# A change to a kernel

A Trainium2 kernel in raw Bass. Each change is traced through the code before it is run; then its result is given, and at the end why.

## The inputs

The reference program's inputs, by name, type and shape:

~~~text
x: float32 [2, 512, 128]
ctx_1024: float32 [2, 154, 128]
L0_xattn_sa_ln_g: float32 [128]
L0_xattn_sa_ln_b: float32 [128]
L0_xattn_sa_in_w: float32 [384, 128]
L0_xattn_sa_in_b: float32 [384]
L0_xattn_sa_out_w: float32 [128, 128]
L0_xattn_sa_out_b: float32 [128]
L0_xattn_ca_q_ln_g: float32 [128]
L0_xattn_ca_q_ln_b: float32 [128]
L0_xattn_ca_kv_ln_g: float32 [128]
L0_xattn_ca_kv_ln_b: float32 [128]
L0_xattn_ca_in_w: float32 [384, 128]
L0_xattn_ca_in_b: float32 [384]
L0_xattn_ca_out_w: float32 [128, 128]
L0_xattn_ca_out_b: float32 [128]
L0_xattn_moe_ln_g: float32 [128]
L0_xattn_moe_ln_b: float32 [128]
L0_xattn_router_w: float32 [8, 128]
L0_xattn_router_b: float32 [8]
L0_xattn_e_fc1_w: float32 [8, 512, 128]
L0_xattn_e_fc1_b: float32 [8, 512]
L0_xattn_e_fc2_w: float32 [8, 128, 512]
L0_xattn_e_fc2_b: float32 [8, 128]
~~~

## The kernel

This version passes the check below. Parts that the changes do not touch are left out, as marked.

~~~python
from contextlib import ExitStack
import concourse.bass as bass
from concourse import mybir
F32 = mybir.dt.float32
BF16 = mybir.dt.bfloat16
ALU = mybir.AluOpType
ACT = mybir.ActivationFunctionType
AX = mybir.AxisListType
P = 128
B, S, D = 2, 512, 128
T = 154
H, DH = 16, 8
E, FF = 8, 512
EPS = 1e-5
QT = S // P
FC = FF // P
TB = T - P
TP = 160
G = H // 4
SCALE = float(DH) ** -0.5
Q_PARTS = (0, 0, 1, 1, 0, 2)
K_PARTS = (0, 1, 0, 1, 2, 0)
SELF_MAX_ROW = DH * len(Q_PARTS)
CROSS_MAX_ROW = SELF_MAX_ROW + 3
(C_SA_G, C_SA_B, C_CQ_G, C_CQ_B, C_KV_G, C_KV_B, C_MO_G, C_MO_B,
 C_SA_BQ, C_SA_BK, C_SA_BV, C_CA_BQ, C_CA_BK, C_CA_BV) = range(14)
C_FC1_B = 14
C_ROUTER = C_FC1_B + E * FC
N_COLS = C_ROUTER + E
R_SA_OUT, R_CA_OUT, R_ROUTER = 0, D, 2 * D
N_ROWS = 2 * D + E
SELF_UNITS = B * H * 2
LEAD = 12
SELF_MAX = B * H * QT
CROSS_MAX = B * G * 8
def make_plan():
    plan = []
    add = plan.append
    def maxima(lo, n):
        for i in range(lo, lo + n):
            add(("max", i))
    plan.extend([("ln", 0), ("hat", 0), ("hT", 0), ("k", 0), ("q", 0), ("v", 0)])
    maxima(0, 16)
    add(("neg", 0))
    maxima(16, 1)
    add(("mT", 0))
    maxima(17, 2 * LEAD - 17)
    beside = {0: [("ln", 1)], 2: [("hat", 1)], 4: [("hT", 1)], 5: [("ctx_ln",)], 6: [("q", 1)], 8: [("k", 1)],
              9: [("ctx_hat",)], 10: [("v", 1)], 12: [("ctx_T",)], 15: [("ctx_k",)], 17: [("ctx_vA",)],
              19: [("ctx_vB",)], 33: [("load_fc1",)],
              40: [("osT", 0)], 42: [("proj", 0)], 43: [("ln", 2)], 44: [("hat", 2)], 46: [("hT", 2)],
              48: [("q", 2)], 57: [("neg", 8)], 58: [("mT", 8)], 61: [("neg", 9)], 62: [("mT", 9)],
              63: [("load_fc2",)]}
    for u in range(SELF_UNITS):
        n = 2 * (u + LEAD)
        if n < SELF_MAX:
            maxima(n, 2)
        elif u >= 54:
            maxima(SELF_MAX + 2 * (u - 54), 2 if u < 62 else 0)
        add(("scores", u))
        if u % 8 == 3 and u + 5 < SELF_UNITS:
            add(("neg", (u + 5) // 8))
        if u % 8 == 5 and u + 3 < SELF_UNITS:
            add(("mT", (u + 3) // 8))
        if u % 4 == 3 and u >= 7:
            add(("pv", u // 4 - 1))
        if u % 8 == 6 and u >= 14:
            add(("oT", u // 8 - 1))
        plan.extend(beside.get(u, []))
    def cross(v):
        add(("scores", SELF_UNITS + v))
    add(("pv", 15))
    maxima(SELF_MAX + 16, 4)
    cross(0)
    add(("oT", 7))
    maxima(SELF_MAX + 20, 4)
    cross(1)
    add(("neg", 10))
    add(("osT", 1))
    cross(2)
    add(("mT", 10))
    add(("proj", 1))
    add(("ln", 3))
    maxima(SELF_MAX + 24, 4)
    cross(3)
    add(("hat", 3))
    add(("pv", 16))
    maxima(SELF_MAX + 28, 4)
    add(("hT", 3))
    add(("neg", 11))
    cross(4)
    add(("q", 3))
    cross(5)
    add(("oT", 8))
    add(("mT", 11))
    add(("pv", 17))
    cross(6)
    cross(7)
    cross(8)
    add(("oT", 9))
    add(("pv", 18))
    cross(9)
    cross(10)
    cross(11)
    add(("pv", 19))
    add(("oT", 10))
    maxima(SELF_MAX + 32, 4)
    add(("oT", 11))
    maxima(SELF_MAX + 36, 4)
    add(("neg", 12))
    add(("osT", 2))
    maxima(SELF_MAX + 40, 2)
    add(("mT", 12))
    maxima(SELF_MAX + 42, 6)
    add(("proj", 2))
    add(("ln", 4))
    add(("neg", 13))
    add(("mT", 13))
    add(("hat", 4))
    maxima(SELF_MAX + 48, 4)
    cross(12)
    cross(13)
    cross(14)
    add(("hT", 4))
    maxima(SELF_MAX + 52, 4)
    add(("neg", 14))
    cross(15)
    add(("pv", 20))
    add(("router", 0))
    add(("mT", 14))
    cross(16)
    cross(17)
    add(("oT", 12))
    add(("gates", 0))
    last = SELF_UNITS + 3 * 6
    after_fc1 = {0: [("gT", 0), ("pv", 21)], 1: [("b2", 0), ("oT", 13)], 2: [("mT", 15), ("pv", 22)],
                 3: [("scores", last + 3), ("scores", last + 4), ("scores", last + 5), ("oT", 14)],
                 4: [("pv", 23)], 5: [("oT", 15)], 6: [("proj", 3), ("ln", 5)], 7: [("hT", 5)],
                 8: [("gates", 1)], 9: [("b2", 1)]}
    after_fc2 = {0: [("scores", last)], 1: [("scores", last + 1), ("scores", last + 2), ("neg", 15)],
                 5: [("osT", 3)], 6: [("hat", 5)], 7: [("router", 1)], 8: [("gT", 1)]}
    for n in range(B * E):
        add(("fc1", n))
        plan.extend(after_fc1.get(n, []))
        if n < 2:
            maxima(SELF_MAX + 56 + 4 * n, 4)
        if n:
            add(("fc2", n - 1))
        if n == E:
            add(("store", 0))
        plan.extend(after_fc2.get(n, []))
    add(("fc2", B * E - 1))
    add(("store", 1))
    return plan
PLAN = make_plan()
MISC_KINDS = ("hT", "q", "k", "v", "ctx_T", "ctx_k", "ctx_vA", "ctx_vB", "mT", "oT", "osT", "proj", "router", "gT", "b2")
MISC_USE = {step: n for n, step in enumerate(s for s in PLAN if s[0] in MISC_KINDS and s != ("k", 0))}
def pieces_of(u):
    if u < SELF_UNITS:
        return range(2 * u, 2 * u + 2)
    c, i = (u - SELF_UNITS) // 3, (u - SELF_UNITS) % 3
    first = 2 * SELF_UNITS + 5 * c + 2 * i
    return range(first, first + (2 if i < 2 else 1))
def probs_slot(m):
    if m < 2 * SELF_UNITS:
        return m % 16
    return (8 * ((m - 2 * SELF_UNITS) // 5) + (m - 2 * SELF_UNITS) % 5) % 16
def quad(m):
    return m // 8 if m < 2 * SELF_UNITS else SELF_UNITS // 4 + (m - 2 * SELF_UNITS) // 5
def last_piece(q):
    return 8 * q + 7 if q < SELF_UNITS // 4 else 2 * SELF_UNITS + 5 * (q - SELF_UNITS // 4) + 4
def last_max(g):
    return 16 * g + 15 if g < 8 else SELF_MAX + 8 * (g - 8) + 7
def number_banks():
    s_ring, m_ring = {}, {}
    for kind, n in (step for step in PLAN if len(step) == 2):
        if kind == "scores":
            for m in pieces_of(n):
                s_ring["scores", m] = len(s_ring)
        elif kind == "fc1":
            for c in range(FC):
                s_ring["fc1", FC * n + c] = len(s_ring)
        elif kind in ("max", "fc2"):
            m_ring[kind, n] = len(m_ring)
    return s_ring, m_ring
S_RING, M_RING = number_banks()
def group_of(w):
    return w // 8 if w < SELF_UNITS else 8 + (w - SELF_UNITS) // 3
def build(nc, x, ctx_in, w_in, w_out, cols, rows, fc1_w, fc2_w, fc2_b, out):
    ctx = ExitStack()
    with ctx:
        def sb(name, shape, dt=F32):
            return ctx.enter_context(nc.sbuf_tensor(name, shape, dt))
        def sem(name):
            return ctx.enter_context(nc.semaphore(name))
# ... lines 196 to 209 left out
        fc1_sb = k_tile[:, 0].bitcast(F32).rearrange("p (e a) n -> p e (a n)", e=E)
        fc2_sb = k_tile[:, 1].bitcast(F32).rearrange("p (e a) n -> p e (a n)", e=E) \
# ... lines 212 to 214 left out
        hidden = v_aug[:, :, :, :, :].rearrange("p b c h w -> p (b c) (h w)")
# ... lines 216 to 236 left out
        hT = sb("hT", [P, 2, S])
        ctxT = sb("ctxT", [P, B * T])
        o_raw = sb("o_raw", [P, 2, S])
        o_rden = sb("o_rden", [P, QT, 4])
        o_tok = sb("o_tok", [P, 2, QT, H, DH])
        oT = sb("oT", [P, S])
# ... lines 243 to 256 left out
        ps_s = ctx.enter_context(nc.psum_tensor("ps_s", [P, 3, 512], F32))
        ps_m = ctx.enter_context(nc.psum_tensor("ps_m", [P, 3, 512], F32))
        ps_o = ctx.enter_context(nc.psum_tensor("ps_o", [P, 512], F32))
        ps_x = ctx.enter_context(nc.psum_tensor("ps_x", [P, 512], F32))
        x_loaded = [sem(f"x_loaded{b}") for b in range(B)]
        ctx_loaded, w_in_loaded, w_out_loaded = sem("ctx_loaded"), sem("w_in_loaded"), sem("w_out_loaded")
        cols_loaded, rows_loaded = sem("cols_loaded"), sem("rows_loaded")
        fc1_loaded, fc2_loaded, fc2_b_loaded = sem("fc1_loaded"), sem("fc2_loaded"), sem("fc2_b_loaded")
        zero_ready = sem("zero_ready")
        ident_ready, ones_ready, lower_ready = sem("ident_ready"), sem("ones_ready"), sem("lower_ready")
        tiles_cleared = [sem(f"tiles_cleared{b}") for b in range(B)]
        ctx_cleared, v_cleared = sem("ctx_cleared"), sem("v_cleared")
        k0_filled = sem("k0_filled")
        key_ones = [sem(f"key_ones{b}") for b in range(B)]
# ... lines 271 to 273 left out
        misc_filled = sem("misc_filled")
# ... lines 275 to 277 left out
        hat_ready = sem("hat_ready")
# ... lines 279 to 287 left out
        m_filled, m_read = sem("m_filled"), sem("m_read")
        neg_split, neg_turned = sem("neg_split"), sem("neg_turned")
        neg_moved = [sem(f"neg_moved{i}") for i in range(2)]
        s_filled, s_read = sem("s_filled"), sem("s_read")
        pv_done, o_copied = sem("pv_done"), sem("o_copied")
        o_normed, oT_ready, mid_ready = sem("o_normed"), sem("oT_ready"), sem("mid_ready")
        logits_shifted, logits_exped, gates_ready = sem("logits_shifted"), sem("logits_exped"), sem("gates_ready")
        gateT_ready, bias_added = sem("gateT_ready"), sem("bias_added")
        combined = sem("combined")
        stored = sem("stored")
        norms = {}
        for step in PLAN:
            if step[0] in ("hat", "ctx_hat"):
                norms[step if step[0] == "hat" else "ctx_hat"] = len(norms)
        def phase_input(p):
            return (x_sb, x_mid, x_out)[p // 2][:, p % 2]
        block = ctx.enter_context(nc.Block())
        def k_on_dve(b):
            return b == 0
        def neg_on_dve(g):
            return g == 0 or g >= 8
        def split_maxima(eng, link, g, waiter):
            if g:
                waiter.wait_ge(misc_filled, MISC_USE[("mT", g - 1)] + 1)
            link(eng.tensor_scalar(neg_full[:, :], row_max[:, g], -1.0, None, ALU.mult))
            link(eng.tensor_copy(neg_part[:, 0], neg_full[:, :]))
            link(eng.tensor_tensor(neg_rest[:, :], neg_full[:, :], neg_part[:, 0], ALU.subtract))
            link(eng.tensor_copy(neg_part[:, 1], neg_rest[:, :]))
            eng.tensor_tensor(neg_part[:, 2], neg_rest[:, :], neg_part[:, 1], ALU.subtract).then_inc(neg_split, 1)
        @block.sync
        def _(sp):
            tokens = x.rearrange("b (t p) d -> b p t d", p=P)
            sp.dma_start(x_sb[:, 0], tokens[0]).then_inc(x_loaded[0], 16)
            sp.dma_start(cols_sb[:, :], cols).then_inc(cols_loaded, 16)
            sp.dma_start(w_in_sb[:, :, :], w_in).then_inc(w_in_loaded, 16)
            sp.dma_start(x_sb[:, 1], tokens[1]).then_inc(x_loaded[1], 16)
            sp.dma_start(ctx_sb[:, :, 0, :], ctx_in[:, 0:P, :].rearrange("b p d -> p b d")).then_inc(ctx_loaded, 16)
            sp.dma_start(ctx_sb[0:TB, :, 1, :], ctx_in[:, P:T, :].rearrange("b p d -> p b d")).then_inc(ctx_loaded, 16)
            sp.dma_start(rows_sb[:, :], rows.partition_broadcast(P)).then_inc(rows_loaded, 16)
            sp.dma_start(w_out_sb[:, :, :], w_out).then_inc(w_out_loaded, 16)
            sp.dma_start(fc2_b_sb[:, :], fc2_b).then_inc(fc2_b_loaded, 16)
            for step in PLAN:
                kind, n = step[0], step[-1]
                if kind == "q":
                    sp.wait_ge(q_low, n + 1)
                    sp.wait_ge(tiles_cleared[n % 2], 2)
                    for r, part in enumerate(Q_PARTS):
                        sp.dma_start(q_tile[DH * r:DH * r + DH, n % 2], q_part[:, part, :]).then_inc(q_moved[n], 16)
                elif kind == "k":
                    sp.wait_ge(ones_ready, 1)
                    for quarter in range(4):
                        sp.dma_start(k_tile[SELF_MAX_ROW:SELF_MAX_ROW + 3, n, 4 * quarter:4 * quarter + 4, :],
                                     ones_row[:, :]).then_inc(key_ones[n], 16)
                    sp.wait_ge(k_low, n + 1)
                    for r, part in enumerate(K_PARTS):
                        sp.dma_start(k_tile[DH * r:DH * r + DH, n], k_part[:, part, :]).then_inc(k_moved[n], 16)
                elif kind == "ctx_k":
                    sp.wait_ge(ctx_cleared, 1)
                    for b in range(B):
                        for half in range(2):
                            sp.dma_start(kc_tile[CROSS_MAX_ROW:CROSS_MAX_ROW + 3, b, 8 * half:8 * half + 8, :],
                                         ones_row[:, 0:8 * TP]).then_inc(ctx_key_ones, 16)
                    sp.wait_ge(k_low, B + 1)
                    for b in range(B):
                        for r, part in enumerate(K_PARTS):
                            sp.dma_start(kc_tile[DH * r:DH * r + DH, b, :, 0:T],
                                         k_part[:, part, b * T:b * T + T]).then_inc(kc_moved, 16)
                elif kind == "mT":
                    sp.wait_ge(neg_turned, n + 1)
                    b, g = n // G % B, n % G
                    row = SELF_MAX_ROW if n < B * G else CROSS_MAX_ROW
                    sp.dma_start(q_tile[row:row + 3, b, 4 * g:4 * g + 4, :],
                                 neg_rows[:, n % 2]).then_inc(neg_moved[n % 2], 16)
                elif kind == "load_fc1":
                    sp.wait_ge(s_filled, S_RING["scores", SELF_UNITS - 1] + 1)
                    sp.dma_start(fc1_sb, fc1_w).then_inc(fc1_loaded, 16)
                elif kind == "load_fc2":
                    sp.wait_ge(s_filled, S_RING["scores", 2 * SELF_UNITS - 1] + 1)
                    sp.dma_start(fc2_sb, fc2_w).then_inc(fc2_loaded, 16)
                elif kind == "store":
                    sp.wait_ge(combined, E * (n + 1))
                    sp.dma_start(out[n].rearrange("(t p) d -> p t d", p=P), x_out[:, n]).then_inc(stored, 16)
            sp.wait_ge(stored, 16 * B)
        @block.gpsimd
        def _(pool):
            steps = [0]
            def link(ins):
                steps[0] += 1
                ins.then_inc(pool_chain, 1)
                pool.wait_ge(pool_chain, steps[0])
# ... lines 378 to 383 left out
            def clear_values(b):
                nc.gpsimd.memset(v_aug[:, b, :, :, DH + 1:], 0.0).then_inc(v_cleared, 1)
                nc.gpsimd.memset(v_aug[:, b, :, :, DH:DH + 1], 1.0).then_inc(v_cleared, 1)
            def clear_first():
                nc.gpsimd.memset(ones_row[:, :], 1.0).then_inc(ones_ready, 1)
                clear_values(0)
# ... lines 390 to 404 left out
            def k_split(n, width, moved):
                pool.wait_ge(k_high, n)
                pool.wait_ge(*moved)
                link(nc.gpsimd.tensor_tensor(k_rest[:, 0:width], k_full[:, 0:width], k_part[:, 0, 0:width], ALU.subtract))
                link(nc.gpsimd.tensor_copy(k_part[:, 1, 0:width], k_rest[:, 0:width]))
                nc.gpsimd.tensor_tensor(k_part[:, 2, 0:width], k_rest[:, 0:width], k_part[:, 1, 0:width],
                                        ALU.subtract).then_inc(k_low, 1)
                pool.wait_ge(k_low, n + 1)
            def inverse_std(out_, var, eps_out, size):
                link(nc.gpsimd.tensor_scalar(eps_out, var, EPS, None, ALU.add))
                return nc.gpsimd.tensor_tensor(out_, eps_out, power[0:size, 0:out_.shape[1]], ALU.pow)
# ... lines 416 to 437 left out
        def _(act):
            def col(c, n=P):
                return cols_sb[0:n, c:c + 1]
# ... lines 441 to 444 left out
            for step in PLAN:
# ... lines 446 to 458 left out
                elif kind == "ctx_k" or kind == "k" and not k_on_dve(n):
                    m, width = (n, S) if kind == "k" else (2, B * T)
                    bias = col(C_SA_BK if kind == "k" else C_CA_BK)
                    act.wait_ge(k_moved[m - 1], 16 * len(K_PARTS))
                    act.wait_ge(k_low, m)
                    nc.scalar.activation(k_part[:, 0, 0:width], ps_x[:, 0:width], ACT.Identity, bias=bias)
                    nc.scalar.activation(k_full[:, 0:width], ps_x[:, 0:width], ACT.Identity, bias=bias) \
                        .then_inc(k_high, 1)
                    act.wait_ge(k_high, m)
                    act.sem_inc(misc_read, 1)
                elif kind == "v":
                    nc.scalar.activation(v_aug[:, n, :, :, 0:DH],
                                         ps_x[:, :].rearrange("p (c h d) -> p c h d", c=QT, d=DH),
                                         ACT.Identity).then_inc(misc_read, 1)
                elif kind == "ctx_T":
                    nc.scalar.activation(ctxT[:, :], ps_x[:, 0:B * T], ACT.Identity, bias=col(C_KV_B),
                                         scale=col(C_KV_G)).then_inc(misc_read, 1)
                elif kind == "ctx_vA":
                    nc.scalar.activation(vc_aug[:, :, :, 0:DH],
                                         ps_x[:, 0:B * D].rearrange("p (b h d) -> p b h d", b=B, d=DH),
                                         ACT.Identity).then_inc(misc_read, 1)
                elif kind == "mT":
                    if n >= 2:
                        act.wait_ge(neg_moved[n % 2], 16 * (n // 2))
                    nc.scalar.activation(neg_rows[:, n % 2], ps_x[0:48, 0:P // 2].bitcast(BF16),
                                         ACT.Identity).then_inc(neg_turned, 1)
                    act.wait_ge(neg_turned, n + 1)
                    act.sem_inc(misc_read, 1)
                elif kind == "scores":
                    for m in pieces_of(n):
                        r = S_RING["scores", m]
                        act.wait_ge(s_filled, r + 1)
                        if quad(m) >= 2:
                            act.wait_ge(pv_done, quad(m) - 1)
                        nc.scalar.activation(probs[:, probs_slot(m)], ps_s[:, r % 3], ACT.Exp,
                                             scale=SCALE).then_inc(s_read, 1)
                elif kind == "pv" and (n >= 16 or n % 2):
                    g = n // 2 if n < 16 else n - 8
                    act.wait_ge(pv_done, n + 1)
                    if g >= 2:
                        act.wait_ge(misc_filled, MISC_USE[("oT", g - 2)] + 1)
                    nc.scalar.activation(o_raw[:, g % 2], ps_o[:, :], ACT.Identity).then_inc(o_copied, 1)
                elif kind == "osT":
                    nc.scalar.activation(oT[:, :], ps_x[:, :], ACT.Identity,
                                         bias=col(C_SA_BV if n < 2 else C_CA_BV)).then_inc(misc_read, 1)
                elif kind == "gates":
                    act.wait_ge(logits_shifted, n + 1)
                    nc.scalar.activation(expd[:, :, :], shifted[:, :, :], ACT.Exp).then_inc(logits_exped, 1)
                elif kind == "gT":
                    nc.scalar.activation(gateT[:, :], ps_x[0:E, :], ACT.Identity).then_inc(misc_read, 1)
                elif kind == "fc1":
                    for c in range(FC):
                        r = S_RING["fc1", FC * n + c]
                        act.wait_ge(s_filled, r + 1)
                        if n >= 2 and c == 0:
                            act.wait_ge(m_filled, M_RING["fc2", n - 2] + 1)
                        nc.scalar.activation(hidden[:, FC * (n % 2) + c], ps_s[:, r % 3], ACT.Gelu,
                                             bias=col(C_FC1_B + FC * (n % E) + c)).then_inc(s_read, 1)
        @block.vector
        def _(dve):
            steps = [0]
            def link(ins):
                steps[0] += 1
                ins.then_inc(dve_chain, 1)
                dve.wait_ge(dve_chain, steps[0])
            nc.vector.memset(zero[:, :], 0.0).then_inc(zero_ready, 1)
            nc.vector.memset(k_tile[:, 0].bitcast(F32), 0.0).then_inc(tiles_cleared[0], 1)
            for step in PLAN:
                kind, n = step[0], step[-1]
                if kind in ("oT", "proj", "router", "b2", "ctx_vB"):
                    dve.wait_ge(misc_filled, MISC_USE[step] + 1)
                if kind == "ln":
                    src = phase_input(n)
                    if n < 2:
                        dve.wait_ge(x_loaded[n], 16)
                    else:
                        dve.wait_ge(mid_ready, n - 1)
                        dve.wait_ge(misc_filled, MISC_USE[("hT", n - 1)] + 1)
                    if n == 1:
                        dve.wait_ge(misc_filled, MISC_USE[("hT", 0)] + 1)
                    for t in range(QT):
                        ins = nc.vector.bn_stats(stats[:, t], src[:, t])
                    link(ins)
                    for t in range(QT):
                        ins = nc.vector.bn_aggr(mean_var[:, t], stats[:, t])
                    ins.then_inc(var_ready, 1)
                elif kind == "hat":
                    src = phase_input(n)
                    dve.wait_ge(rstd_ready, norms["hat", n] + 1)
                    for t in range(QT):
                        ins = nc.vector.tensor_scalar(x_hat[:, t], src[:, t], mean_var[:, t, 0:1], rstd[:, t:t + 1],
                                                      ALU.subtract, ALU.mult)
                    ins.then_inc(hat_ready, 1)
                elif kind == "ctx_ln":
                    dve.wait_ge(ctx_loaded, 32)
                    for c, size in ((0, P), (1, TB)):
                        for b in range(B):
# ... lines 556 to 561 left out
                elif kind == "ctx_hat":
                    dve.wait_ge(rstd_ready, norms["ctx_hat"] + 1)
                    for c, size in ((0, P), (1, TB)):
                        for b in range(B):
# ... lines 566 to 660 left out
                elif kind == "fc2":
                    b, e, r = n // E, n % E, M_RING[step]
                    dve.wait_ge(m_filled, r + 1)
                    if e == 0:
                        dve.wait_ge(misc_read, MISC_USE[("b2", b)] + 1)
                    for t in range(QT):
                        ins = nc.vector.scalar_tensor_tensor(out=x_out[:, b, t], in0=ps_m[:, r % 3, t * D:t * D + D],
                                                             scalar=gate[:, b, t, e:e + 1], in1=x_out[:, b, t],
                                                             op0=ALU.mult, op1=ALU.add)
                    ins.then_inc(combined, 1)
                    dve.wait_ge(combined, n + 1)
                    dve.sem_inc(m_read, 1)
        @block.tensor
        def _(pe):
            pe.wait_ge(ident_ready, 1)
            def transposes(src, cols_of, rows_in=P):
                for t in range(QT):
                    mm = nc.tensor.transpose(ps_x[0:cols_of, t * P:t * P + rows_in], src(t), ident[0:rows_in, 0:rows_in])
                return mm
            for step in PLAN:
                kind, n = step[0], step[-1]
                if step == ("k", 0):
                    pe.wait_ge(w_in_loaded, 16)
                    pe.wait_ge(misc_read, MISC_USE[("hT", 0)] + 1)
                    nc.tensor.matmul(ps_o[:, :], w_in_sb[:, 0, D:2 * D], hT[:, 0], start=True, stop=True) \
                        .then_inc(k0_filled, 1)
                    continue
                if MISC_USE.get(step):
                    pe.wait_ge(misc_read, MISC_USE[step])
                mm = None
                if kind == "hT":
                    pe.wait_ge(hat_ready, n + 1)
                    mm = transposes(lambda t: x_hat[:, t], P)
                elif kind == "q":
                    a = 0 if n < 2 else 1
                    pe.wait_ge(w_in_loaded, 16)
                    pe.wait_ge(misc_read, MISC_USE[("hT", n)] + 1)
                    mm = nc.tensor.matmul(ps_x[:, :], w_in_sb[:, a, 0:D], hT[:, n % 2], start=True, stop=True)
                elif kind == "k":
# ... lines 700 to 751 left out
                elif kind == "scores":
                    g = group_of(n)
                    pe.wait_ge(neg_moved[g % 2], 16 * (g // 2 + 1))
                    for k, m in enumerate(pieces_of(n)):
                        r = S_RING["scores", m]
                        if r >= 3:
                            pe.wait_ge(s_read, r - 2)
                        if n < SELF_UNITS:
                            b, h, c = n // 32, 4 * (n // 8 % G) + n % 4, 2 * (n % 8 // 4) + k
                            mm = nc.tensor.matmul(ps_s[:, r % 3], k_tile[:, b, h, c * P:c * P + P], q_tile[:, b, h],
                                                  start=True, stop=True)
                        else:
# ... lines 764 to 769 left out
                            else:
                                for j in range(4):
                                    mm = nc.tensor.matmul(ps_s[32 * j:32 * j + 32, r % 3], kc_tile[:, b, h0 + j, P:TP],
                                                          q_tile[:, b, h0 + j], start=True, stop=True,
                                                          tile_position=(0, 32 * j))
                        mm.then_inc(s_filled, 1)
                    mm = None
                elif kind == "pv":
                    pe.wait_ge(s_read, S_RING["scores", last_piece(n)] + 1)
                    if n < 16:
                        b, g, half = n // 8, n // 2 % G, n % 2
                        if half == 0 and n:
                            pe.wait_ge(o_copied, n // 2)
                        if n % 8 == 0:
                            pe.wait_ge(misc_read, MISC_USE[("v", b)] + 1)
                            pe.wait_ge(v_cleared, 2 * (b + 1))
                        for k in range(2):
                            for j in range(4):
                                mm = nc.tensor.matmul(ps_o[32 * j:32 * j + 32, :], v_aug[:, b, 2 * half + k, 4 * g + j],
                                                      probs[:, probs_slot(8 * n + 2 * j + k)],
                                                      start=(half == 0 and k == 0), stop=(half == 1 and k == 1),
                                                      tile_position=(0, 32 * j), skip_group_check=True)
                    else:
                        c = n - 16
                        b, g = c // G, c % G
                        pe.wait_ge(o_copied, n - 8)
                        if c == 0:
                            pe.wait_ge(misc_read, MISC_USE[("ctx_vB",)] + 1)
                            pe.wait_ge(ctx_cleared, 7)
                        nc.tensor.matmul(ps_o[:, :], vc_diag[:, b, g].rearrange("p j c -> p (j c)"),
                                         probs[:, probs_slot(2 * SELF_UNITS + 5 * c + 4)],
                                         start=True, stop=False, skip_group_check=True)
                        for j in range(4):
                            mm = nc.tensor.matmul(ps_o[32 * j:32 * j + 32, :], vc_aug[:, b, 4 * g + j],
                                                  probs[:, probs_slot(2 * SELF_UNITS + 5 * c + j)],
                                                  start=False, stop=True, tile_position=(0, 32 * j),
                                                  skip_group_check=True)
                    mm.then_inc(pv_done, 1)
                    mm = None
                elif kind == "oT":
                    pe.wait_ge(o_copied, n + 1)
                    mm = transposes(lambda t: o_raw[:, n % 2, t * P:t * P + P], P)
                elif kind == "osT":
                    pe.wait_ge(o_normed, n + 1)
                    mm = transposes(lambda t: o_tok[:, n % 2, t].rearrange("p h d -> p (h d)"), P)
                elif kind == "proj":
                    pe.wait_ge(w_out_loaded, 16)
                    pe.wait_ge(misc_read, MISC_USE[("osT", n)] + 1)
                    for t in range(QT):
                        mm = nc.tensor.matmul(ps_x[:, t * D:t * D + D], oT[:, t * P:t * P + P], w_out_sb[:, n // 2],
                                              start=True, stop=True)
                elif kind == "router":
                    pe.wait_ge(misc_read, MISC_USE[("hT", 4 + n)] + 1)
                    for t in range(QT):
                        mm = nc.tensor.matmul(ps_x[:, t * E:t * E + E], hT[:, n, t * P:t * P + P],
# ... lines 825 to 828 left out
                elif kind == "b2":
                    pe.wait_ge(fc2_b_loaded, 16)
                    pe.wait_ge(misc_read, MISC_USE[("gT", n)] + 1)
                    for t in range(QT):
                        mm = nc.tensor.matmul(ps_x[:, t * D:t * D + D], gateT[:, t * P:t * P + P], fc2_b_sb[:, :],
                                              start=True, stop=True)
                elif kind == "fc1":
                    b, e = n // E, n % E
                    if n == 0:
                        pe.wait_ge(fc1_loaded, 16)
                    if e == 0:
                        pe.wait_ge(misc_read, MISC_USE[("hT", 4 + b)] + 1)
                    for c in range(FC):
                        r = S_RING["fc1", FC * n + c]
                        pe.wait_ge(s_read, r - 2)
                        nc.tensor.matmul(ps_s[:, r % 3], fc1_sb[:, e, c * P:c * P + P], hT[:, b],
                                         start=True, stop=True).then_inc(s_filled, 1)
                elif kind == "fc2":
                    b, e = n // E, n % E
                    if n == 0:
                        pe.wait_ge(fc2_loaded, 16)
                    r = M_RING[step]
                    pe.wait_ge(s_read, S_RING["fc1", FC * n + FC - 1] + 1)
                    pe.wait_ge(m_read, r - 2)
                    for t in range(QT):
                        for c in range(FC):
                            mm = nc.tensor.matmul(ps_m[:, r % 3, t * D:t * D + D],
                                                  hidden[:, FC * (n % 2) + c, t * P:t * P + P], fc2_sb[:, e, c],
                                                  start=(c == 0), stop=(c == FC - 1))
                    mm.then_inc(m_filled, 1)
                    mm = None
                if mm is not None:
                    mm.then_inc(misc_filled, 1)
def kernel(x, ctx_1024, L0_xattn_sa_ln_g, L0_xattn_sa_ln_b, L0_xattn_sa_in_w, L0_xattn_sa_in_b, L0_xattn_sa_out_w,
           L0_xattn_sa_out_b, L0_xattn_ca_q_ln_g, L0_xattn_ca_q_ln_b, L0_xattn_ca_kv_ln_g, L0_xattn_ca_kv_ln_b,
           L0_xattn_ca_in_w, L0_xattn_ca_in_b, L0_xattn_ca_out_w, L0_xattn_ca_out_b, L0_xattn_moe_ln_g,
# ... lines 865 to 870 left out
    def head_minor(a):
        return np.asarray(a).reshape(H, DH, -1).transpose(1, 0, 2).reshape(D, -1)
    def w_in(a):
        a = np.asarray(a)
        return np.concatenate([head_minor(a[0:D]), head_minor(a[D:2 * D]), a[2 * D:]], axis=0).T
    def b_in(a):
        a = np.asarray(a)
        return [head_minor(a[0:D])[:, 0], head_minor(a[D:2 * D])[:, 0], a[2 * D:]]
# ... lines 879 to 898 left out
    args = [nc.dram_tensor(k, a.shape, mb.dt.from_np(a.dtype), kind="ExternalInput").ap() for k, a in arrays.items()]
    out = nc.dram_tensor("out", (B, S, D), F32, kind="ExternalOutput").ap()
# ... lines 901 to 904 left out
~~~

## The check

Each version is built for the chip and then run in the instruction-level simulator with its race detector on. The run must end, and the outputs must be finite and agree with the reference within bounds. A version can fail by a data race, a semaphore race, a deadlock, NaN or inf, wrong values, a read of memory that it has not written, or a refusal by the build. The simulator fills memory that was never written with NaN and refuses most reads of bytes that still belong to an earlier tile.

## Change 1, to the kernel above

~~~diff
--- before.py
+++ after.py
@@ -33,12 +33,16 @@
 LEAD = 12
 SELF_MAX = B * H * QT
 CROSS_MAX = B * G * 8
+FC2_FIRST = 6
 def make_plan():
     plan = []
     add = plan.append
     def maxima(lo, n):
         for i in range(lo, lo + n):
             add(("max", i))
+    def cross_maxima(g, half=None):
+        lo = SELF_MAX + 8 * (g - 8)
+        maxima(lo + 4 * (half or 0), 8 if half is None else 4)
     plan.extend([("ln", 0), ("hat", 0), ("hT", 0), ("k", 0), ("q", 0), ("v", 0)])
     maxima(0, 16)
     add(("neg", 0))
@@ -48,15 +52,15 @@
     beside = {0: [("ln", 1)], 2: [("hat", 1)], 4: [("hT", 1)], 5: [("ctx_ln",)], 6: [("q", 1)], 8: [("k", 1)],
               9: [("ctx_hat",)], 10: [("v", 1)], 12: [("ctx_T",)], 15: [("ctx_k",)], 17: [("ctx_vA",)],
               19: [("ctx_vB",)], 33: [("load_fc1",)],
-              40: [("osT", 0)], 42: [("proj", 0)], 43: [("ln", 2)], 44: [("hat", 2)], 46: [("hT", 2)],
-              48: [("q", 2)], 57: [("neg", 8)], 58: [("mT", 8)], 61: [("neg", 9)], 62: [("mT", 9)],
-              63: [("load_fc2",)]}
-    for u in range(SELF_UNITS):
+              39: [("osT", 0)], 41: [("proj", 0)], 42: [("ln", 2)], 43: [("hat", 2)], 45: [("hT", 2)],
+              46: [("q", 2)], 53: [("neg", 8)], 54: [("mT", 8)], 55: [("neg", 9)]}
+    first = SELF_UNITS - 8
+    for u in range(first):
         n = 2 * (u + LEAD)
         if n < SELF_MAX:
             maxima(n, 2)
-        elif u >= 54:
-            maxima(SELF_MAX + 2 * (u - 54), 2 if u < 62 else 0)
+        if u >= 51:
+            maxima(SELF_MAX + 4 * (u - 51), 4)
         add(("scores", u))
         if u % 8 == 3 and u + 5 < SELF_UNITS:
             add(("neg", (u + 5) // 8))
@@ -67,94 +71,68 @@
         if u % 8 == 6 and u >= 14:
             add(("oT", u // 8 - 1))
         plan.extend(beside.get(u, []))
-    def cross(v):
+    beside = {0: [("mT", 9)], 1: [("neg", 10), ("pv", 13)], 2: [("mT", 10)], 3: [("neg", 11)],
+              4: [("mT", 11), ("pv", 16), ("oT", 6)], 7: [("pv", 17), ("oT", 8)], 10: [("pv", 18), ("oT", 9)]}
+    for v in range(12):
+        if v < 3:
+            maxima(SELF_MAX + 4 * (v + 5), 4)
         add(("scores", SELF_UNITS + v))
-    add(("pv", 15))
-    maxima(SELF_MAX + 16, 4)
-    cross(0)
-    add(("oT", 7))
-    maxima(SELF_MAX + 20, 4)
-    cross(1)
-    add(("neg", 10))
-    add(("osT", 1))
-    cross(2)
-    add(("mT", 10))
-    add(("proj", 1))
-    add(("ln", 3))
-    maxima(SELF_MAX + 24, 4)
-    cross(3)
-    add(("hat", 3))
-    add(("pv", 16))
-    maxima(SELF_MAX + 28, 4)
-    add(("hT", 3))
-    add(("neg", 11))
-    cross(4)
-    add(("q", 3))
-    cross(5)
-    add(("oT", 8))
-    add(("mT", 11))
-    add(("pv", 17))
-    cross(6)
-    cross(7)
-    cross(8)
-    add(("oT", 9))
-    add(("pv", 18))
-    cross(9)
-    cross(10)
-    cross(11)
-    add(("pv", 19))
-    add(("oT", 10))
-    maxima(SELF_MAX + 32, 4)
-    add(("oT", 11))
-    maxima(SELF_MAX + 36, 4)
-    add(("neg", 12))
-    add(("osT", 2))
-    maxima(SELF_MAX + 40, 2)
-    add(("mT", 12))
-    maxima(SELF_MAX + 42, 6)
-    add(("proj", 2))
-    add(("ln", 4))
-    add(("neg", 13))
-    add(("mT", 13))
-    add(("hat", 4))
-    maxima(SELF_MAX + 48, 4)
-    cross(12)
-    cross(13)
-    cross(14)
-    add(("hT", 4))
-    maxima(SELF_MAX + 52, 4)
-    add(("neg", 14))
-    cross(15)
-    add(("pv", 20))
-    add(("router", 0))
-    add(("mT", 14))
-    cross(16)
-    cross(17)
-    add(("oT", 12))
-    add(("gates", 0))
-    last = SELF_UNITS + 3 * 6
-    after_fc1 = {0: [("gT", 0), ("pv", 21)], 1: [("b2", 0), ("oT", 13)], 2: [("mT", 15), ("pv", 22)],
-                 3: [("scores", last + 3), ("scores", last + 4), ("scores", last + 5), ("oT", 14)],
-                 4: [("pv", 23)], 5: [("oT", 15)], 6: [("proj", 3), ("ln", 5)], 7: [("hT", 5)],
-                 8: [("gates", 1)], 9: [("b2", 1)]}
-    after_fc2 = {0: [("scores", last)], 1: [("scores", last + 1), ("scores", last + 2), ("neg", 15)],
-                 5: [("osT", 3)], 6: [("hat", 5)], 7: [("router", 1)], 8: [("gT", 1)]}
+        plan.extend(beside.get(v, []))
+    beside = {0: [("load_fc2", 0)], 1: [("pv", 19), ("oT", 10)], 3: [("oT", 11)], 4: [("osT", 2)],
+              5: [("proj", 2), ("ln", 4), ("pv", 14)], 6: [("hat", 4)], 7: [("hT", 4), ("load_fc2", 1)]}
+    for i in range(8):
+        add(("scores", first + i))
+        plan.extend(beside.get(i, []))
+    def cross(g, i):
+        return ("scores", SELF_UNITS + 3 * (g - 8) + i)
+    def cmax(g, half):
+        lo = SELF_MAX + 8 * (g - 8) + 4 * half
+        return [("max", i) for i in range(lo, lo + 4)]
+    beside = {
+        0: [("oT", 7), ("gT", 0)],
+        1: [("osT", 1)],
+        2: [("b2", 0)],
+        3: [("proj", 1), ("ln", 3), ("hat", 3)],
+        5: [("hT", 3)],
+        6: [("q", 3)],
+        9: cmax(12, 0), 10: cmax(12, 1), 11: [("neg", 12), *cmax(13, 0)],
+        12: [("mT", 12)],
+        13: [*cmax(13, 1), ("neg", 13)],
+        14: [cross(12, 0), *cmax(14, 0), ("mT", 13)],
+        15: [cross(12, 1), cross(12, 2), *cmax(14, 1), ("neg", 14)],
+        16: [cross(13, 0), ("mT", 14)],
+        17: [("pv", 20), cross(13, 1), cross(13, 2), *cmax(15, 0), *cmax(15, 1), ("neg", 15)],
+        18: [cross(14, 0), ("oT", 12), ("mT", 15)],
+        19: [("pv", 21), cross(14, 1), cross(14, 2)],
+        20: [("oT", 13), cross(15, 0)],
+        21: [("pv", 22), cross(15, 1), cross(15, 2)],
+        22: [("oT", 14)],
+        23: [("pv", 23)],
+        24: [("oT", 15)],
+        25: [("osT", 3)],
+        26: [("proj", 3), ("ln", 5), ("hat", 5)],
+        28: [("hT", 5)],
+        29: [("router", 1), ("gates", 1)],
+        31: [("gT", 1)],
+        33: [("b2", 1)],
+    }
+    portions = []
     for n in range(B * E):
-        add(("fc1", n))
-        plan.extend(after_fc1.get(n, []))
-        if n < 2:
-            maxima(SELF_MAX + 56 + 4 * n, 4)
+        portions += [[("fc1", FC * n), ("fc1", FC * n + 1)], [("fc1", FC * n + 2), ("fc1", FC * n + 3)]]
         if n:
-            add(("fc2", n - 1))
+            portions += [[("fc2_half", n - 1)], [("fc2", n - 1)]]
         if n == E:
-            add(("store", 0))
-        plan.extend(after_fc2.get(n, []))
-    add(("fc2", B * E - 1))
-    add(("store", 1))
+            portions[-1].append(("store", 0))
+    portions += [[("fc2_half", B * E - 1)], [("fc2", B * E - 1), ("store", 1)]]
+    plan.extend([("pv", 15), ("router", 0), ("gates", 0)])
+    for i, portion in enumerate(portions):
+        plan.extend(portion)
+        plan.extend(beside.get(i, []))
     return plan
 PLAN = make_plan()
 MISC_KINDS = ("hT", "q", "k", "v", "ctx_T", "ctx_k", "ctx_vA", "ctx_vB", "mT", "oT", "osT", "proj", "router", "gT", "b2")
 MISC_USE = {step: n for n, step in enumerate(s for s in PLAN if s[0] in MISC_KINDS and s != ("k", 0))}
+ORDER = {step: sum(s[0] == step[0] for s in PLAN[:n]) for n, step in enumerate(PLAN)}
 def pieces_of(u):
     if u < SELF_UNITS:
         return range(2 * u, 2 * u + 2)
@@ -162,9 +140,7 @@
     first = 2 * SELF_UNITS + 5 * c + 2 * i
     return range(first, first + (2 if i < 2 else 1))
 def probs_slot(m):
-    if m < 2 * SELF_UNITS:
-        return m % 16
-    return (8 * ((m - 2 * SELF_UNITS) // 5) + (m - 2 * SELF_UNITS) % 5) % 16
+    return 8 * (ORDER["pv", quad(m)] % 2) + (m % 8 if m < 2 * SELF_UNITS else (m - 2 * SELF_UNITS) % 5)
 def quad(m):
     return m // 8 if m < 2 * SELF_UNITS else SELF_UNITS // 4 + (m - 2 * SELF_UNITS) // 5
 def last_piece(q):
@@ -178,8 +154,7 @@
             for m in pieces_of(n):
                 s_ring["scores", m] = len(s_ring)
         elif kind == "fc1":
-            for c in range(FC):
-                s_ring["fc1", FC * n + c] = len(s_ring)
+            s_ring["fc1", n] = len(s_ring)
         elif kind in ("max", "fc2"):
             m_ring[kind, n] = len(m_ring)
     return s_ring, m_ring
@@ -261,7 +236,8 @@
         x_loaded = [sem(f"x_loaded{b}") for b in range(B)]
         ctx_loaded, w_in_loaded, w_out_loaded = sem("ctx_loaded"), sem("w_in_loaded"), sem("w_out_loaded")
         cols_loaded, rows_loaded = sem("cols_loaded"), sem("rows_loaded")
-        fc1_loaded, fc2_loaded, fc2_b_loaded = sem("fc1_loaded"), sem("fc2_loaded"), sem("fc2_b_loaded")
+        fc1_loaded, fc2_b_loaded = sem("fc1_loaded"), sem("fc2_b_loaded")
+        fc2_loaded = [sem(f"fc2_loaded{i}") for i in range(2)]
         zero_ready = sem("zero_ready")
         ident_ready, ones_ready, lower_ready = sem("ident_ready"), sem("ones_ready"), sem("lower_ready")
         tiles_cleared = [sem(f"tiles_cleared{b}") for b in range(B)]
@@ -299,6 +275,8 @@
         for step in PLAN:
             if step[0] in ("hat", "ctx_hat"):
                 norms[step if step[0] == "hat" else "ctx_hat"] = len(norms)
+        turned = [MISC_USE[step] for step in PLAN if step[0] == "oT"]
+        hats_turned = [MISC_USE[step] for step in PLAN if step[0] == "hT"]
         def phase_input(p):
             return (x_sb, x_mid, x_out)[p // 2][:, p % 2]
         block = ctx.enter_context(nc.Block())
@@ -362,8 +340,9 @@
                     sp.wait_ge(s_filled, S_RING["scores", SELF_UNITS - 1] + 1)
                     sp.dma_start(fc1_sb, fc1_w).then_inc(fc1_loaded, 16)
                 elif kind == "load_fc2":
-                    sp.wait_ge(s_filled, S_RING["scores", 2 * SELF_UNITS - 1] + 1)
-                    sp.dma_start(fc2_sb, fc2_w).then_inc(fc2_loaded, 16)
+                    sp.wait_ge(s_filled, S_RING["scores", 2 * (SELF_UNITS - 8 if n == 0 else SELF_UNITS) - 1] + 1)
+                    experts = slice(0, FC2_FIRST) if n == 0 else slice(FC2_FIRST, E)
+                    sp.dma_start(fc2_sb[:, experts], fc2_w[:, experts]).then_inc(fc2_loaded[n], 16)
                 elif kind == "store":
                     sp.wait_ge(combined, E * (n + 1))
                     sp.dma_start(out[n].rearrange("(t p) d -> p t d", p=P), x_out[:, n]).then_inc(stored, 16)
@@ -488,16 +467,16 @@
                     for m in pieces_of(n):
                         r = S_RING["scores", m]
                         act.wait_ge(s_filled, r + 1)
-                        if quad(m) >= 2:
-                            act.wait_ge(pv_done, quad(m) - 1)
+                        if ORDER["pv", quad(m)] >= 2:
+                            act.wait_ge(pv_done, ORDER["pv", quad(m)] - 1)
                         nc.scalar.activation(probs[:, probs_slot(m)], ps_s[:, r % 3], ACT.Exp,
                                              scale=SCALE).then_inc(s_read, 1)
                 elif kind == "pv" and (n >= 16 or n % 2):
-                    g = n // 2 if n < 16 else n - 8
-                    act.wait_ge(pv_done, n + 1)
-                    if g >= 2:
-                        act.wait_ge(misc_filled, MISC_USE[("oT", g - 2)] + 1)
-                    nc.scalar.activation(o_raw[:, g % 2], ps_o[:, :], ACT.Identity).then_inc(o_copied, 1)
+                    o = ORDER["oT", n // 2 if n < 16 else n - 8]
+                    act.wait_ge(pv_done, ORDER[step] + 1)
+                    if o >= 2:
+                        act.wait_ge(misc_filled, turned[o - 2] + 1)
+                    nc.scalar.activation(o_raw[:, o % 2], ps_o[:, :], ACT.Identity).then_inc(o_copied, 1)
                 elif kind == "osT":
                     nc.scalar.activation(oT[:, :], ps_x[:, :], ACT.Identity,
                                          bias=col(C_SA_BV if n < 2 else C_CA_BV)).then_inc(misc_read, 1)
@@ -507,13 +486,12 @@
                 elif kind == "gT":
                     nc.scalar.activation(gateT[:, :], ps_x[0:E, :], ACT.Identity).then_inc(misc_read, 1)
                 elif kind == "fc1":
-                    for c in range(FC):
-                        r = S_RING["fc1", FC * n + c]
-                        act.wait_ge(s_filled, r + 1)
-                        if n >= 2 and c == 0:
-                            act.wait_ge(m_filled, M_RING["fc2", n - 2] + 1)
-                        nc.scalar.activation(hidden[:, FC * (n % 2) + c], ps_s[:, r % 3], ACT.Gelu,
-                                             bias=col(C_FC1_B + FC * (n % E) + c)).then_inc(s_read, 1)
+                    r = S_RING[step]
+                    act.wait_ge(s_filled, r + 1)
+                    if n >= 2 * FC and n % FC == 0:
+                        act.wait_ge(m_filled, M_RING["fc2", n // FC - 2] + 1)
+                    nc.scalar.activation(hidden[:, n % (2 * FC)], ps_s[:, r % 3], ACT.Gelu,
+                                         bias=col(C_FC1_B + n % (E * FC))).then_inc(s_read, 1)
         @block.vector
         def _(dve):
             steps = [0]
@@ -532,10 +510,9 @@
                     if n < 2:
                         dve.wait_ge(x_loaded[n], 16)
                     else:
-                        dve.wait_ge(mid_ready, n - 1)
-                        dve.wait_ge(misc_filled, MISC_USE[("hT", n - 1)] + 1)
-                    if n == 1:
-                        dve.wait_ge(misc_filled, MISC_USE[("hT", 0)] + 1)
+                        dve.wait_ge(mid_ready, ORDER["proj", n - 2] + 1)
+                    if n:
+                        dve.wait_ge(misc_filled, hats_turned[ORDER[step] - 1] + 1)
                     for t in range(QT):
                         ins = nc.vector.bn_stats(stats[:, t], src[:, t])
                     link(ins)
@@ -689,7 +666,7 @@
                     pe.wait_ge(misc_read, MISC_USE[step])
                 mm = None
                 if kind == "hT":
-                    pe.wait_ge(hat_ready, n + 1)
+                    pe.wait_ge(hat_ready, ORDER[step] + 1)
                     mm = transposes(lambda t: x_hat[:, t], P)
                 elif kind == "q":
                     a = 0 if n < 2 else 1
@@ -779,7 +756,7 @@
                     if n < 16:
                         b, g, half = n // 8, n // 2 % G, n % 2
                         if half == 0 and n:
-                            pe.wait_ge(o_copied, n // 2)
+                            pe.wait_ge(o_copied, ORDER["oT", n // 2])
                         if n % 8 == 0:
                             pe.wait_ge(misc_read, MISC_USE[("v", b)] + 1)
                             pe.wait_ge(v_cleared, 2 * (b + 1))
@@ -792,7 +769,7 @@
                     else:
                         c = n - 16
                         b, g = c // G, c % G
-                        pe.wait_ge(o_copied, n - 8)
+                        pe.wait_ge(o_copied, ORDER["oT", n - 8])
                         if c == 0:
                             pe.wait_ge(misc_read, MISC_USE[("ctx_vB",)] + 1)
                             pe.wait_ge(ctx_cleared, 7)
@@ -807,10 +784,10 @@
                     mm.then_inc(pv_done, 1)
                     mm = None
                 elif kind == "oT":
-                    pe.wait_ge(o_copied, n + 1)
-                    mm = transposes(lambda t: o_raw[:, n % 2, t * P:t * P + P], P)
+                    pe.wait_ge(o_copied, ORDER[step] + 1)
+                    mm = transposes(lambda t: o_raw[:, ORDER[step] % 2, t * P:t * P + P], P)
                 elif kind == "osT":
-                    pe.wait_ge(o_normed, n + 1)
+                    pe.wait_ge(o_normed, ORDER[step] + 1)
                     mm = transposes(lambda t: o_tok[:, n % 2, t].rearrange("p h d -> p (h d)"), P)
                 elif kind == "proj":
                     pe.wait_ge(w_out_loaded, 16)
@@ -833,29 +810,31 @@
                         mm = nc.tensor.matmul(ps_x[:, t * D:t * D + D], gateT[:, t * P:t * P + P], fc2_b_sb[:, :],
                                               start=True, stop=True)
                 elif kind == "fc1":
-                    b, e = n // E, n % E
+                    b, e, c = n // FC // E, n // FC % E, n % FC
+                    r = S_RING[step]
                     if n == 0:
                         pe.wait_ge(fc1_loaded, 16)
-                    if e == 0:
+                    if e == 0 and c == 0:
                         pe.wait_ge(misc_read, MISC_USE[("hT", 4 + b)] + 1)
-                    for c in range(FC):
-                        r = S_RING["fc1", FC * n + c]
-                        pe.wait_ge(s_read, r - 2)
-                        nc.tensor.matmul(ps_s[:, r % 3], fc1_sb[:, e, c * P:c * P + P], hT[:, b],
-                                         start=True, stop=True).then_inc(s_filled, 1)
-                elif kind == "fc2":
-                    b, e = n // E, n % E
-                    if n == 0:
-                        pe.wait_ge(fc2_loaded, 16)
-                    r = M_RING[step]
-                    pe.wait_ge(s_read, S_RING["fc1", FC * n + FC - 1] + 1)
-                    pe.wait_ge(m_read, r - 2)
-                    for t in range(QT):
+                    pe.wait_ge(s_read, r - 2)
+                    nc.tensor.matmul(ps_s[:, r % 3], fc1_sb[:, e, c * P:c * P + P], hT[:, b],
+                                     start=True, stop=True).then_inc(s_filled, 1)
+                elif kind in ("fc2_half", "fc2"):
+                    e, r = n % E, M_RING["fc2", n]
+                    if kind == "fc2_half":
+                        if n == 0:
+                            pe.wait_ge(fc2_loaded[0], 16)
+                        if n == FC2_FIRST:
+                            pe.wait_ge(fc2_loaded[1], 16)
+                        pe.wait_ge(s_read, S_RING["fc1", FC * n + FC - 1] + 1)
+                        pe.wait_ge(m_read, r - 2)
+                    for t in (0, 1) if kind == "fc2_half" else (2, 3):
                         for c in range(FC):
                             mm = nc.tensor.matmul(ps_m[:, r % 3, t * D:t * D + D],
                                                   hidden[:, FC * (n % 2) + c, t * P:t * P + P], fc2_sb[:, e, c],
                                                   start=(c == 0), stop=(c == FC - 1))
-                    mm.then_inc(m_filled, 1)
+                    if kind == "fc2":
+                        mm.then_inc(m_filled, 1)
                     mm = None
                 if mm is not None:
                     mm.then_inc(misc_filled, 1)
~~~

### Trace

1. Hunks in order.
- `make_plan`: new step order. Self units 56..63 move behind cross units 64..75. `fc1` steps are per chunk, `fc2` splits into `fc2_half` and `fc2`, and `load_fc2` splits in two.
- `ORDER`, `probs_slot`: probs halves chosen by pv order.
- `number_banks`: one s ring entry per `fc1` step.
- `fc2_loaded` becomes two semaphores; `turned` and `hats_turned` are added.
- SP: `load_fc2` in parts 0:6 and 6:8 of `fc2_sb` (k_tile[:, 1]).
- ScalarE: waits on `pv_done` and `misc_filled`, `o_raw` slot, `fc1` per chunk.
- VectorE: `ln` waits.
- TensorE: `hT`, `pv`, `oT`, `osT` waits; `fc1` and `fc2_half`/`fc2`.

2. Maxima coverage. Self: `n = 2 * (u + LEAD)` ends with 126,127 at u=51. Cross: u=51..55 give 128..147, v=0..2 give 148..159. Portions 9,10,11,13,14,15,17 give 160..191. neg 8 (u=53) needs up to 135, issued at u=52. neg 9 (u=55) needs 143, u=54. neg 10 (v1) needs 151, v0. neg 11 (v3) needs 159, v2. neg 12 to 15 stand at p11, p13, p15, p17, after maxima at p10, p13, p15, p17. `split_maxima` waits on mT g-1: mT 7 is put in at u=53 ahead of neg 8, mT 8 at 54, 9 at v0, 10 at v2, 12 at p12, 13 at p14, 14 at p16. Every wait points backwards in the plan.

3. `neg_moved`. Does the late group 7 meet the wrong increments? It waits `neg_moved[1] >= 16 * (7 // 2 + 1)` = 64. Units of groups 9 and 11 have already made TensorE wait for 80 and 96. ScalarE mT 9 waits `16 * (9 // 2)` = 64 before filling `neg_rows[:, 1]`, so mT 7 landed first. The Trainium skill says two DMAs in flight on one semaphore can pass a wait early; those waits keep a single DMA in flight per semaphore. Batch 1 groups: scores of group 12 at p14 (mT 12 p12), 13 at p16 (mT p14), 14 at p18 (p16), 15 at p20 (p18). Closed.

4. q_tile. q 2 at u=46 overwrites q_tile[:, 0]; its last self reader is unit 31. q 3 stands at p6 and overwrites q_tile[:, 1]; units 56..63, its last self readers, are before the portions. mT 8 writes rows 51..53 of batch 0, while the self maxima sit in rows 48..50. Cross maxima 160 and on start at p9, after q 3.

5. pv order: 0..13, 16, 17, 18, 19, 14, 15, 20..23. `ORDER` gives 16->14, 19->17, 14->18, 15->19, 20->20. Scores wait for the pv two places earlier. Unit 64 (order 14) needs pv 12, at u=55. Unit 67 needs pv 13, v1. v6 needs pv 16, v4. v9 needs pv 17, v7. Unit 56 (order 18) needs pv 18, v10. Unit 60 needs pv 19, i1. Group 12 (p14) needs pv 14; group 13 (p16) pv 15; group 14 (p18) pv 20 at p17; group 15 (p20) pv 21 at p19. All precede, so neither deadlock nor overwritten probs. The slot index, 8 times parity plus 0..7 or 0..4, stays in 16.

6. Does each pv have its scores? pv 13: piece 111 = unit 55. pv 14 at i5: piece 119 = unit 59, i3. pv 19: unit 75. pv 20 (p17): group 12 finished at p15. pv 23 (p23): group 15 finished at p21. Good.

7. ps_o accumulation. pv 12/13 and 14/15 each lie with no other pv between, so no foreign `start` cuts a group. oT order is 0..6, 8, 9, 10, 11, 7, 12..15, the same as the order in which ScalarE copies. pv 16 waits `o_copied` 7, pv 14 waits 11, pv 20 waits 12; each equals the copies due before it.

8. `o_raw` slots. Copy o waits on `turned[o - 2]`. pv 17 (o=8) needs oT 6, v4. pv 18 needs oT 8, v7. pv 19 needs oT 9, v10. pv 15 (o=11) needs oT 10, i1. pv 21 (o=13) needs oT 7, p0. pv 23 needs oT 13, p20. TensorE reads `ORDER[step] % 2`, the same slot. Closed.

9. osT order 0, 2, 1, 3, waits 1, 2, 3, 4 on `o_normed`. oT 11 is at i3 ahead of osT 2 at i4, oT 7 at p0 ahead of osT 1 at p1, oT 15 at p24 ahead of osT 3 at p25. The line that increments `o_normed` is left out; one increment per four oT steps fits both the old waits `n + 1` and the new ones. o_tok[:, 0] is rewritten by oT 8 after osT 0; o_tok[:, 1] by oT 12 (p18) after osT 1.

10. proj order 0, 2, 1, 3; `mid_ready` waits 1, 2 (ln 4), 3 (ln 3), 4 (ln 5). ln order equals hT order 0, 1, 2, 4, 3, 5, so `hats_turned[ORDER[step] - 1]` names the previous reader of `x_hat`: ln 4 -> hT 2, ln 3 -> hT 4 at i7, ln 5 -> hT 3 at p5. `norms` follows the hat steps of the plan. The Pool lines for ln are left out. hT[:, 0] holds hT 4 through fc1 0..31; hT 3 and hT 5 use slot 1, and q 3 has read slot 1 before hT 5 at p28. fc1 32 is at p30, after hT 5.

11. fc2 load over live keys? Viewed as float32, k_tile[:, 1] is 16 heads of 256, and `(e a)` with e=8 gives two heads per expert. Experts 0..5 cover heads 0..11. Units 56..63 read h = 12 + n%4, heads 12..15. The first load waits for piece 111, unit 55, the last reader of heads 8..11; self maxima end at u=51 and matmuls complete in program order per the Trainium skill's TensorE page. The second load, heads 12..15, waits for piece 127. TensorE waits `fc2_loaded[0]` at fc2_half 0 and `fc2_loaded[1]` at fc2_half 6. Closed.

12. `hidden` over v_aug. fc1 4..7 (p2, p3) write batch 1's values. pv 15 precedes the portions, and `s_filled` for those chunks follows it on TensorE. fc1 8 at p6 waits for fc2 0, filled at p5. Bias index `n % 32` equals 4e + c.

13. ps_m ring. Does a max between `fc2_half` and `fc2` shift r? Halves stand at p4, 8, 12, 16 and so on, and p62. Maxima follow p9, 10, 11, 13, 14, 15, 17, none after a half. So r % 3 and `m_read >= r - 2` name the right bank. Interposed mT 12 and scores at p12, p16 use ps_x and ps_s.

14. Gates and stores. b2 0 at p2 before fc2 0 at p5. b2 1 at p33 before fc2 8 at p37, after gT 1 at p31 and gates 1 at p29. store 0 is in p33 after fc2 7; SP needs no later mT then. `combined` reaches 8 there, 16 at the end.

15. Forecast. No fault found. The riskiest new access is the early load of experts 0..5 into k_tile[:, 1] with eight self units pending; the wait on piece 111 and the head mapping close it. What remains open is order-dependent counting in the lines left out for oT, proj and Pool. The forecast is a pass.

Verdict before the run: it passes the check (chance of passing: 84 in 100).

### Result

The version passed the check.

## Why change 1 passed

A near version deadlocked:

~~~text
DeadlockException: Deadlock detected!
simulate(): machine quiescent with 50 timeline(s) still parked — deadlock:
  core 0 I-166: parked on SemWait { wait: SyncWait { sync_type: semaphore, id: 150, ant_name: Some("neg_turned"), wait_mode: sem_ge_imm, wait_value: Some(13), wait_reg: None }, receive_overhead_ns: 0 }
  core 0 I-1862: parked on SemWait { wait: SyncWait { sync_type: semaphore, id: 147, ant_name: Some("m_filled"), wait_mode: sem_ge_imm, wait_value: Some(171), wait_reg: None }, receive_overhead_ns: 7 }
[cut]
~~~

From that version to this one:

~~~diff
--- before.py
+++ after.py
@@ -96,11 +96,11 @@
         5: [("hT", 3)],
         6: [("q", 3)],
-        10: cmax(12, 0), 11: cmax(12, 1) + [("neg", 12)],
-        12: [*cmax(13, 0), ("mT", 12)],
+        9: cmax(12, 0), 10: cmax(12, 1), 11: [("neg", 12), *cmax(13, 0)],
+        12: [("mT", 12)],
         13: [*cmax(13, 1), ("neg", 13)],
         14: [cross(12, 0), *cmax(14, 0), ("mT", 13)],
         15: [cross(12, 1), cross(12, 2), *cmax(14, 1), ("neg", 14)],
-        16: [cross(13, 0), *cmax(15, 0), ("mT", 14)],
-        17: [("pv", 20), cross(13, 1), cross(13, 2), *cmax(15, 1), ("neg", 15)],
+        16: [cross(13, 0), ("mT", 14)],
+        17: [("pv", 20), cross(13, 1), cross(13, 2), *cmax(15, 0), *cmax(15, 1), ("neg", 15)],
         18: [cross(14, 0), ("oT", 12), ("mT", 15)],
         19: [("pv", 21), cross(14, 1), cross(14, 2)],
~~~

`number_banks` gives each `fc2` its ring number at the `fc2` step, but `fc2_half` already waits `m_read >= r - 2` with that number. Any `max` between the two raises r while standing behind that wait on TensorE. With k maxima between them the wait exceeds the entries issued before it by k - 2, so more than two can never be satisfied, and the plan places maxima here in fours.

Here 160 maxima precede the portions. `fc2` 0 and 1 take r 160 and 161, the maxima at portions 9, 10 and 11 take 162 to 173, and `fc2` 2 takes 174. Its half at portion 12 waits for 172, with 174 entries already issued. Half 3, at portion 16, waits for 185 (r 187), with 187 issued.

The near version put `cmax(13, 0)` at portion 12, after the half. Then only entries 0 to 169 were issued before a wait for 172, and maxima 170 to 173 and `("mT", 12)` sat behind it. The message agrees: `m_filled` 171 is the wait for entry 170, and `neg_turned` 13 is SP's wait for mT 12. Which instructions the ids are is likely, not named; TensorE's own wait is not in the printed part. `cmax(15, 0)` at portion 16 would have stalled the same way: 189 wanted, 187 issued (not run). The rule comes from the code, and the message bears it out.

On a chip. No chip run of this version is shown, and a pass in the simulator leaves that open.

The trace in hindsight. The forecast was right. Step 13 decided it: it lists the halves at p4, 8, 12, 16 and the maxima after p9, 10, 11, 13, 14, 15, 17, "none after a half", which is exactly the difference from the near version. It put the question as one of banks and did not work out that four maxima there would leave `m_read >= r - 2` unreachable. Step 9 (`o_normed`) and step 10 (the Pool lines for `ln`) rested on left-out lines, and step 11 on a partly left-out view of `fc2_sb`. The pass settles those doubts for the simulator only.

To carry over. When a step is split and its ring number is assigned at the later part while the earlier part waits on that number, look for other users of the ring between the parts in the plan, and compare the awaited count with the entries issued before the wait.
